# A change to a kernel

A Trainium2 kernel in raw Bass. Each change is traced through the code before it is run; then its result is given, and at the end why.

## The inputs

The reference program's inputs, by name, type and shape:

~~~text
x: float32 [32, 128, 1024]
ctx_4096: float32 [32, 128, 1024]
L0_xattn_Wq: float32 [64, 128]
L0_xattn_bq: float32 [64]
L0_xattn_Wk: float32 [64, 128]
L0_xattn_bk: float32 [64]
L0_xattn_Wv: float32 [128, 128]
L0_xattn_bv: float32 [128]
L0_ffn_weight: float32 [1024, 1024]
L0_ffn_bias: float32 [1024]
L0_ffn_gate_w: float32 [8, 1024]
L0_ffn_in_channel_scale: float32 [8, 1024]
L0_ffn_out_channel_scale: float32 [8, 1024]
L1_xattn_Wq: float32 [1024, 1024]
L1_xattn_bq: float32 [1024]
L1_xattn_Wk: float32 [1024, 1024]
L1_xattn_bk: float32 [1024]
L1_ffn_A: float32 [8, 16, 1024]
L1_ffn_B: float32 [8, 1024, 16]
L1_ffn_Wr: float32 [8, 1024]
L1_ffn_br: float32 [8]
~~~

## The kernel

This version passes the check below. Parts that the changes do not touch are left out, as marked.

~~~python
from contextlib import ExitStack
import concourse.bass as bass
from concourse import mybir
F32 = mybir.dt.float32
F32R = mybir.dt.float32r
ALU = mybir.AluOpType
ACT = mybir.ActivationFunctionType
AX_X = mybir.AxisListType.X
P = 128
HALF = 512
EPS = 1e-5
class Steps:
    def __init__(self, sem, per):
        self.sem, self.per = sem, per
    def begin(self, b):
        self.base, self.n = b * self.per, 0
    def chain(self, engine, instruction):
        self.n += 1
        instruction.then_inc(self.sem, 1)
        engine.wait_ge(self.sem, self.base + self.n)
    def end(self):
        assert self.n == self.per, (self.n, self.per)
def build(nc, x, ctx_, wq0, bq0, wk0, bk0, wv0, bv0, w_ffn, b_ffn, gate, ics, ocs,
          wq1, bq1, wk1, bk1, a1, b1, wr1, br1, out):
    NB, S, D = x.shape
    DQK = wq0.shape[0]
    E = gate.shape[0]
    R = a1.shape[1]
    HR = E * R
    T = D // P
    SCALE1 = float(D) ** -0.5
    LORA = 2.0 * E
    TS = T // 2
    assert S == P and HR == P and 2 * DQK == P and D == 2 * HALF
    top = ExitStack()
    with top:
        def sb(name, shape, dt=F32, stack=top):
            return stack.enter_context(nc.sbuf_tensor(name, shape, dt))
        def sem(name, stack=top):
            return stack.enter_context(nc.semaphore(name))
        ident = sb("ident", [P, P])
        ones = sb("ones", [P, T])
        minus_half = sb("minus_half", [P, 1])
        wqkT = sb("wqkT", [P, P])
        wvT = sb("wvT", [P, P])
        bqk_col = sb("bqk_col", [P, 1])
        bv_col = sb("bv_col", [P, 1])
        signT = sb("signT", [P, T, D], F32R)
        gateT = sb("gateT", [P, T, 32])
        fold = sb("fold", [P, E])
        ics3 = sb("ics3", [96, D], F32R)
        ocs3 = sb("ocs3", [96, D], F32R)
        bias_rows = sb("bias_rows", [P, D])
        with ExitStack() as before:
            wf_first = sb("wf_first", [P, TS, D], F32, before)
            wf_last = sb("wf_last", [P, T - TS, D], F32, before)
        m_hi = sb("m_hi", [P, T, D], F32R)
# ... lines 58 to 63 left out
        SLOTS = 8
        m_ring = sb("m_ring", [P, SLOTS, HALF], F32R)
        m_low = nc.dram_tensor("m_low", [2 * T, P, HALF], F32, kind="Internal").ap()
        key_bias = sb("key_bias", [P, T])
        query_bias = sb("query_bias", [P, D])
        bqbk = sb("bqbk", [P, 1])
        lowT = sb("lowT", [P, T, HR + E])
        bT_hi = sb("bT_hi", [P, D], F32R)
        bT_lo = sb("bT_lo", [P, D], F32R)
        br_rows = sb("br_rows", [P, E])
        with ExitStack() as tmp:
# ... lines 75 to 88 left out
            def of_tile(ft, of_split, of_whole):
                return of_split[:, ft, :, :] if ft < TS else of_whole[:, ft - TS, :, :]
# ... lines 91 to 98 left out
            bank = [tmp.enter_context(nc.psum_tensor(f"setup{i}", [P, HALF], F32)) for i in range(8)]
# ... lines 100 to 123 left out
            def low_stage(ft, cols):
                return m_lo_last[:, ft, cols] if ft < TS else m_hi[:, ft - TS, cols]
# ... lines 126 to 132 left out
            with nc.Block() as block:
                @block.sync
                def _(sp):
# ... lines 136 to 144 left out
                    for n, (kind, i) in enumerate(groups):
                        if kind == "m":
                            ft, h = f_order[i // 2], i % 2
                            sp.wait_ge(copied, sum(g[0] != "sign" for g in groups[:n + 1]))
                            sp.dma_start(m_low[h * T + ft],
                                         low_stage(ft, slice(h * HALF, (h + 1) * HALF)).bitcast(F32)).then_inc(m_stored[ft], 16)
                    for ft in range(T):
                        sp.wait_ge(m_stored[ft], 2 * 16)
                @block.gpsimd
                def _(pool):
                    nc.gpsimd.memset(ident[:, :], 0.0).then_inc(ident_made, 1)
                    pool.wait_ge(ident_made, 1)
                    nc.gpsimd.affine_select(out=ident[:, :], in_=ident[:, :], compare_op=ALU.not_equal, fill=1.0,
                                            base=0, pattern=[[-1, P]], channel_multiplier=1).then_inc(ident_made, 1)
                    nc.gpsimd.memset(ones[:, :], 1.0).then_inc(ones_made, 1)
                    nc.gpsimd.memset(minus_half[:, :], -0.5)
                    nc.gpsimd.memset(gateT[:, :, :], 0.0).then_inc(fold_made, 1)
# ... lines 162 to 167 left out
                def _(act):
                    act.dma_start(a_nat[:, :, :].rearrange("p t d -> p (t d)"),
                                  a1.rearrange("h r d -> (h r) d")).then_inc(low_in, 16)
                    for h in range(E):
                        act.dma_start(b_nat[:, :, h * R:(h + 1) * R],
                                      b1[h].rearrange("(t p) r -> p t r", p=P)).then_inc(low_in, 16)
                    act.dma_start(bq1_col[:, :], bq1.rearrange("(t p) -> p t", p=P), allow_slow_non_contiguous=True).then_inc(bias_in, 16)
                    act.dma_start(bk1_col[:, :], bk1.rearrange("(t p) -> p t", p=P), allow_slow_non_contiguous=True).then_inc(bias_in, 16)
                    n_small = 0
                    for dst, src in (
# ... lines 178 to 203 left out
                def _(dve):
                    def split_keys(n):
                        nat, lo = of_tile(f_order[n], wk_nat_split, wk_nat_whole), of_tile(f_order[n], wk_lo_split, wk_lo_whole)
                        dve.wait_ge(wk_in[n], 16)
                        nc.vector.tensor_copy(wk_hi[n % 2][:, :, :], nat).then_inc(wk_hi_made, 1)
                        dve.wait_ge(wk_hi_made, n + 1)
                        nc.vector.tensor_tensor(lo, nat, wk_hi[n % 2][:, :, :].bitcast(F32), ALU.subtract).then_inc(wk_lo_made, 1)
# ... lines 211 to 218 left out
                    for n, (kind, i) in enumerate(groups):
                        if kind == "sign":
                            continue
                        if (kind, i) == ("m", 0):
                            dve.wait_ge(bias_in, 2 * 16)
                            dve.wait_ge(zeroed, 4)
                            for parts, first, full in ((bq_parts, bq_first, bq1_col), (bk_parts, bk_first, bk1_col)):
                                nc.vector.tensor_copy(parts[:, :, 0], full[:, :]).then_inc(bias_split, 1)
                                nc.vector.tensor_copy(first[:, :, 0], full[:, :]).then_inc(bias_split, 1)
                            dve.wait_ge(bias_split, 4)
                            for parts, full in ((bq_parts, bq1_col), (bk_parts, bk1_col)):
# ... lines 230 to 280 left out
                def _(pe):
                    mm = nc.tensor.matmul
                    pe.wait_ge(ident_made, 2)
                    for n, (kind, i) in enumerate(groups):
                        if n >= 8:
                            by_act = groups[n - 8][0] == "sign"
                            pe.wait_ge(signed if by_act else copied,
                                       sum((g[0] == "sign") == by_act for g in groups[:n - 7]))
                        s = bank[n % 8]
# ... lines 290 to 337 left out
                        elif kind == "bq_rows":
                            lo = of_tile(f_order[i], wk_lo_split, wk_lo_whole)
                            pe.wait_ge(bias_split, 6)
                            for t in range(T):
                                mm(s[0:2, 0:P], bq_parts[:, t, :], wk_hi[i % 2][:, t, :], start=t == 0, stop=False)
                                last = mm(s[0:2, 0:P], bq_first[:, t, :], lo[:, t, :], start=False, stop=t == T - 1)
                        else:
                            pe.wait_ge(copied, sum(g[0] != "sign" for g in groups[:n - i]))
                            last = mm(s[:, :], ones[0:2, 0:1].to_broadcast([2, P]), bq_rows[:, i * HALF:(i + 1) * HALF],
                                      start=True, stop=True)
                        last.then_inc(filled, 1)
        with ExitStack() as shared_memory:
# ... lines 350 to 359 left out
        cT_hi = sb("cT_hi", [P, T, P], F32R)
        cT_lo = sb("cT_lo", [P, T, P], F32R)
        neg_max = sb("neg_max", [P, T])
        prob = [sb(f"prob{i}", [P, D]) for i in range(2)]
        p_hi = [sb(f"p_hi{i}", [P, D], F32R) for i in range(2)]
        p_lo = [sb(f"p_lo{i}", [P, D], F32R) for i in range(2)]
        p_sum = sb("p_sum", [P, D])
        x1 = sb("x1", [P, D])
        kw = x1
        kwT = sb("kwT", [P, T, P])
        den_inv = sb("den_inv", [P, T])
        den_rows = prob[0]
        unread = prob[1]
        res = sb("res", [P, D])
        xnT = sb("xnT", [P, T, P])
        oscale = sb("oscale", [P, D])
        c_val = sb("c_val", [P, D])
        stat = [sb(f"stat{i}", [P, 12]) for i in range(4)]
        mean_var = [sb(f"mean_var{i}", [P, 2]) for i in range(4)]
        neg_mean = [sb(f"neg_mean{i}", [P, 1]) for i in range(4)]
        var_eps = [sb(f"var_eps{i}", [P, 1]) for i in range(4)]
        rstd = [sb(f"rstd{i}", [P, 1]) for i in range(4)]
        shift = [sb(f"shift{i}", [P, 1]) for i in range(4)]
        logit = sb("logit", [P, E])
        r_max = [sb(f"r_max{i}", [P, 1]) for i in range(3)]
        r_bias = sb("r_bias", [P, 1])
        r_exp = [sb(f"r_exp{i}", [P, E]) for i in range(2)]
        r_sum = [sb(f"r_sum{i}", [P, 1]) for i in range(3)]
        r_inv = [sb(f"r_inv{i}", [P, 1]) for i in range(3)]
        route = sb("route", [P, E])
        route3 = sb("route3", [P, 96], F32R)
        route3T = sb("route3T", [96, P], F32R)
        key_sum = sb("key_sum", [P, 1])
        key_col = sb("key_col", [P, 1])
        xn_1 = xn_3 = p_sum
        xn_2 = oscale
        result = oscale
        attn = sb("attn", [P, P])
        gate_parts = attn
        attnT = sb("attnT", [P, P])
        low = sb("low", [P, HR])
        lowT_hi = sb("lowT_hi", [P, P], F32R)
        lowT_lo = sb("lowT_lo", [P, P], F32R)
        def psum(name, shape):
            return top.enter_context(nc.psum_tensor(name, shape, F32))
        scores = [psum(f"scores{i}", [P, D]) for i in range(2)]
        acc = psum("acc", [P, D])
        shared = [psum(f"shared{i}", [P, HALF]) for i in range(2)]
        const_made = sem("const_made")
        c_loaded = sem("c_loaded")
        xn_loaded = sem("xn_loaded")
        x1_loaded = sem("x1_loaded")
        val_loaded = sem("val_loaded")
        stored = sem("stored")
        var_ready = [sem(f"var_ready{i}") for i in range(4)]
        shift_ready = [sem(f"shift_ready{i}") for i in range(4)]
        normed = [sem(f"normed{i}") for i in range(4)]
        cT_done = sem("cT_done")
        qk_done = sem("qk_done")
        doubled = sem("doubled")
        v_done = sem("v_done")
        maxscores_done = sem("maxscores_done")
        kw_unit_done = sem("kw_unit_done")
        m_loaded = [sem(f"m_loaded{i}") for i in range(SLOTS)]
        max_turned = sem("max_turned")
        scores_done = sem("scores_done")
        pv_done = sem("pv_done")
        den_done = sem("den_done")
        den_turned = sem("den_turned")
        kwT_done = sem("kwT_done")
        xnT_done = [None] + [sem(f"xnT_done{i}") for i in (1, 2, 3)]
        gate_done = sem("gate_done")
        gate_parts_ready = sem("gate_parts_ready")
        route_done = sem("route_done")
        routeT_done = sem("routeT_done")
        iscale_done = sem("iscale_done")
        oscale_done = sem("oscale_done")
        ffn_done = sem("ffn_done")
        sc1_done = sem("sc1_done")
        attnT_done = sem("attnT_done")
        att_done = sem("att_done")
        low_done = sem("low_done")
        lowT_done = sem("lowT_done")
        out_done = sem("out_done")
# ... lines 444 to 456 left out
        p_lo_ready = sem("p_lo_ready")
        p_summed = sem("p_summed")
        den_inv_ready = sem("den_inv_ready")
        den_rows_ready = sem("den_rows_ready")
        x1_ready = sem("x1_ready")
        kwT_ready = sem("kwT_ready")
        key_col_ready = sem("key_col_ready")
        xnT_a_ready = [None] + [sem(f"xnT_a_ready{i}") for i in (1, 2, 3)]
# ... lines 465 to 478 left out
        x3_ready = sem("x3_ready")
# ... lines 480 to 491 left out
        KW_UNITS = (4, 5, 7, 8, 11, 12, 13, 14, 16)
        def half(h):
            return slice(h * HALF, (h + 1) * HALF)
        def tile4(buf, h):
            return buf[:, 4 * h:4 * h + 4, :].rearrange("p t c -> p (t c)")
        def nth(per, b, n):
            if isinstance(b, int):
                return max(0, per * min(b, NB - 1) + n)
            return b * per + n
        def iterations(engine, body):
            for k in range(3):
                body(k, True, k >= 1, k >= 2)
            with engine.Fori(3, NB) as k:
                body(k, True, True, True)
            body(NB, False, True, True)
            body(NB + 1, False, False, True)
        with nc.Block() as block:
            @block.sync
            def _(sp):
                def low_unit(u):
                    sp.dma_start(m_ring[:, u % SLOTS, :].bitcast(F32), m_low[u]).then_inc(m_loaded[u % SLOTS], 16)
                def body(k, prepare, attend, chain):
                    b, a, c = k, k - 1, k - 2
                    if chain:
# ... lines 516 to 550 left out
            def _(pool):
                def norm_scale(i, b):
                    pool.wait_ge(var_ready[i], nth(1, b, 1))
                    pool.wait_ge(normed[i], nth(2, b - 1, 2) if i == 3 else nth(1, b - 1, 1))
                    pool_norm[i].begin(b)
                    pool_norm[i].chain(pool, nc.gpsimd.tensor_tensor(rstd[i][:, :], var_eps[i][:, :], minus_half[:, :], ALU.pow))
                    nc.gpsimd.tensor_tensor(shift[i][:, :], neg_mean[i][:, :], rstd[i][:, :], ALU.mult).then_inc(shift_ready[i], 1)
                    pool_norm[i].end()
                def body(k, prepare, attend, chain):
                    b, a, c = k, k - 1, k - 2
                    if chain:
# ... lines 562 to 574 left out
            def _(act):
                def normalize(i, b, to, src):
                    act.wait_ge(shift_ready[i], nth(1, b, 1))
                    nc.scalar.activation(to[:, :], src[:, :], ACT.Identity, bias=shift[i][:, :],
                                         scale=rstd[i][:, :]).then_inc(normed[i], 1)
                def normalize_half(i, b, h, to, src):
                    act.wait_ge(shift_ready[i], nth(1, b, 1))
                    nc.scalar.activation(to[:, half(h)], src[:, half(h)], ACT.Identity, bias=shift[i][:, :],
                                         scale=rstd[i][:, :]).then_inc(normed[i], 1)
                def evict_den(a, h):
                    act.wait_ge(den_turned, nth(2, a, h + 1))
                    act.wait_ge(x1_ready, nth(2, a - 1, 2))
                    nc.scalar.activation(den_rows[:, half(h)], scores[1][:, half(h)], ACT.Identity).then_inc(den_rows_ready, 1)
                def transposed_half(i, c):
                    act.wait_ge(xnT_done[i], nth(2, c, 1))
                    nc.scalar.activation(tile4(xnT, 0), shared[0][:, :], ACT.Identity).then_inc(xnT_a_ready[i], 1)
                def body(k, prepare, attend, chain):
                    b, a, c = k, k - 1, k - 2
                    if chain:
# ... lines 594 to 597 left out
                        act.wait_ge(xnT_done[1], nth(2, c, 2))
                        nc.scalar.activation(tile4(xnT, 1), shared[1][:, :], ACT.Identity).then_inc(xnT_b_ready[1], 1)
                    if chain:
                        act.wait_ge(gate_done, nth(1, c, 1))
# ... lines 602 to 612 left out
                    if chain:
                        for h in range(2):
                            act.wait_ge(y_ready, nth(2, c, h + 1))
                            act.wait_ge(ffn_done, nth(2, c - 1, 2))
                            nc.scalar.activation(tile4(y_hi, h), tile4(xnT, h), ACT.Identity).then_inc(y_hi_ready, 1)
                    if chain:
                        for h in range(2):
                            act.wait_ge(oscale_done, nth(2, c, h + 1))
                            act.wait_ge(stored, nth(16, c - 1, 16))
                            nc.scalar.activation(oscale[:, half(h)], shared[h][:, :], ACT.Identity).then_inc(oscale_ready, 1)
                    if attend:
                        act.wait_ge(kw_unit_done, nth(16, a, 16))
                        nc.scalar.activation(kw[:, half(1)], acc[:, half(1)], ACT.Identity).then_inc(kw_ready, 1)
                    for s in range(T):
                        if chain and s == 1:
                            act.wait_ge(key_col_ready, nth(1, c, 1))
                        if attend:
                            act.wait_ge(scores_done, nth(8, a, s + 1))
                            act.wait_ge(p_lo_ready, nth(8, a, s - 1))
                            act.wait_ge(p_summed, nth(7, a, (-1, 0, 1)[s] if s < 3 else s - 2))
                            nc.scalar.activation(prob[s % 2][:, :], scores[s % 2][:, :], ACT.Exp).then_inc(exp_ready, 1)
                        if chain and s == 4:
                            act.wait_ge(y_lo_ready, nth(2, c, 2))
                            transposed_half(2, c)
                        if attend:
                            act.wait_ge(exp_ready, nth(8, a, s + 1))
                            act.wait_ge(pv_done, nth(8, a, s - 1))
                            nc.scalar.activation(p_hi[s % 2][:, :], prob[s % 2][:, :], ACT.Identity).then_inc(p_hi_ready, 1)
                        if chain and s == 3:
                            act.wait_ge(x2_ready, nth(2, c, 2))
                            normalize(2, c, xn_2, res)
                        if chain and s == 6:
                            act_chain.begin(c)
                            act.wait_ge(s_max_ready, nth(1, c, 1))
                            act_chain.chain(act, nc.scalar.activation(r_bias[:, :], r_max[1][:, :], ACT.Identity, scale=SCALE1))
                            act_chain.end()
                            act.wait_ge(attnT_done, nth(1, c - 1, 1))
                            nc.scalar.activation(attn[:, :], shared[0][:, 0:P], ACT.Exp, bias=r_bias[:, :], scale=SCALE1,
                                                 accum_out=r_sum[1][:, :]).then_inc(attn_ready, 1)
                        if prepare and s == 6:
                            normalize(0, b, xn, xn)
                        if chain and s == 6:
                            act.wait_ge(attnT_done, nth(1, c, 1))
                            act.wait_ge(att_done, nth(2, c - 1, 2))
                            nc.scalar.activation(attnT[:, :], shared[1][:, 0:P], ACT.Identity).then_inc(attnT_ready, 1)
                    if prepare:
                        for h in range(2):
                            act.wait_ge(qk_done, nth(2, b, h + 1))
                            nc.scalar.activation(q_hl[0:DQK, half(h)], scores[0][0:DQK, half(h)], ACT.Identity,
                                                 bias=bqk_col[0:DQK, :]).then_inc(q_hi_ready, 1)
                            nc.scalar.activation(k_hh[DQK:P, half(h)], scores[0][DQK:P, half(h)], ACT.Identity,
                                                 bias=bqk_col[DQK:P, :]).then_inc(k_hi_ready, 1)
                    if prepare:
                        act.wait_ge(cT_done, nth(2, b, 1))
                        act.wait_ge(kw_unit_done, nth(16, b - 1, 16))
# ... lines 668 to 680 left out
                    if prepare:
                        act.wait_ge(v_done, nth(2, b, 1))
                        act.wait_ge(pv_done, nth(8, b - 1, 8))
                        nc.scalar.activation(tile4(v_hi, 0), scores[1][:, half(0)], ACT.Identity).then_inc(v_hi_ready, 1)
                        act.wait_ge(v_done, nth(2, b, 2))
                        nc.scalar.activation(tile4(v_hi, 1), scores[1][:, half(1)], ACT.Identity).then_inc(v_hi_ready, 1)
                    if chain:
                        act.wait_ge(l_max_ready, nth(1, c, 1))
# ... lines 689 to 695 left out
            def _(dve):
# ... lines 697 to 702 left out
                def statistics_first(i, b, src):
                    dve.wait_ge(shift_ready[i], nth(1, b - 1, 1))
                    nc.vector.bn_stats(stat[i][:, 0:6], src[:, half(0)])
                def statistics_rest(steps, i, src):
                    steps.chain(dve, nc.vector.bn_stats(stat[i][:, 6:12], src[:, half(1)]))
                    nc.vector.memset(var_eps[i][:, :], EPS)
                    steps.chain(dve, nc.vector.bn_aggr(mean_var[i][:, :], stat[i][:, :]))
                    nc.vector.tensor_scalar(neg_mean[i][:, :], mean_var[i][:, 0:1], -1.0, None, ALU.mult)
                    nc.vector.tensor_tensor(var_eps[i][:, :], mean_var[i][:, 1:2], var_eps[i][:, :], ALU.add).then_inc(var_ready[i], 1)
                def statistics(steps, i, b, src):
                    statistics_first(i, b, src)
                    statistics_rest(steps, i, src)
                def row_maximum(a, t):
                    dve.wait_ge(maxscores_done, nth(8, a, t + 1))
                    dve.wait_ge(max_turned, nth(1, a - 1, 1))
                    nc.vector.tensor_reduce(neg_max[:, t:t + 1], scores[t % 2][:, :], AX_X, ALU.max,
                                            negate=True).then_inc(row_max, 1)
                def transposed_half(i, c):
                    dve.wait_ge(xnT_done[i], nth(2, c, 2))
                    nc.vector.tensor_copy(tile4(xnT, 1), shared[1][:, :]).then_inc(xnT_b_ready[i], 1)
                def key_remainder(b, h):
                    dve.wait_ge(k_hi_ready, nth(2, b, h + 1))
                    nc.vector.scalar_tensor_tensor(k_l1[DQK:P, half(h)], scores[0][DQK:P, half(h)], bqk_col[DQK:P, :],
                                                   k_hh[DQK:P, half(h)].bitcast(F32), ALU.add,
                                                   ALU.subtract).then_inc(k_ready, 1)
                def x1_half(a, h):
                    dve.wait_ge(den_rows_ready, nth(2, a, h + 1))
                    dve_attend.chain(dve, nc.vector.tensor_tensor(den_rows[:, half(h)], acc[:, half(h)], den_rows[:, half(h)], ALU.mult))
                    nc.vector.scalar_tensor_tensor(x1[:, half(h)], den_rows[:, half(h)], bv_col[:, :], x1[:, half(h)],
                                                   ALU.add, ALU.add).then_inc(x1_ready, 1)
                def y_remainder(c, h):
                    dve.wait_ge(y_hi_ready, nth(2, c, h + 1))
                    dve.wait_ge(ffn_done, nth(2, c - 1, 2))
                    nc.vector.tensor_tensor(tile4(y_lo, h), tile4(xnT, h), tile4(y_hi, h).bitcast(F32),
                                            ALU.subtract).then_inc(y_lo_ready, 1)
                def keys_turned(a, h):
                    dve.wait_ge(sc1_done, nth(1, a - 1, 1))
                    dve.wait_ge(kwT_done, nth(2, a, 2 - h))
                    nc.vector.tensor_tensor(kwT[:, 4 * h:4 * h + 4, :], shared[h][:, :].rearrange("p (t c) -> p t c", t=4),
                                            key_bias[:, 4 * h:4 * h + 4].unsqueeze(2).to_broadcast([P, 4, P]),
                                            ALU.add).then_inc(kwT_ready, 1)
                def half_of_x2(c, h):
                    dve.wait_ge(ffn_done, nth(2, c, h + 1))
                    dve.wait_ge(oscale_ready, nth(2, c, h + 1))
                    dve_chain.chain(dve, nc.vector.tensor_tensor(oscale[:, half(h)], shared[h][:, :], oscale[:, half(h)], ALU.mult))
                    nc.vector.tensor_tensor(res[:, half(h)], res[:, half(h)], oscale[:, half(h)], ALU.add).then_inc(x2_ready, 1)
                def body(k, prepare, attend, chain):
# ... lines 750 to 758 left out
                    if chain:
                        dve.wait_ge(route_done, nth(1, c, 1))
                        nc.vector.tensor_reduce(r_max[0][:, :], shared[0][:, P:P + E], AX_X, ALU.max,
                                                negate=True).then_inc(r_max_ready, 1)
                    if attend:
                        row_maximum(a, 3)
# ... lines 765 to 776 left out
                    if chain:
                        for h in range(2):
                            dve.wait_ge(iscale_done, nth(2, c, h + 1))
                            nc.vector.tensor_tensor(tile4(xnT, h), tile4(xnT, h), shared[h][:, :], ALU.mult).then_inc(y_ready, 1)
                    if attend:
                        row_maximum(a, 6)
# ... lines 783 to 788 left out
                    if attend:
                        dve.wait_ge(max_turned, nth(1, a, 1))
                        for h in range(2):
                            nc.vector.tensor_tensor(
                                q_m[0:T, half(h)].rearrange("r (t j) -> r t j", t=4),
                                scores[0][0:T, 0:P].unsqueeze(1).to_broadcast([T, 4, P]),
                                ident[0:T, 4 * h:4 * h + 4].unsqueeze(2).to_broadcast([T, 4, P]),
                                ALU.mult).then_inc(max_ready, 1)
                    if chain:
                        dve.wait_ge(val_loaded, nth(16, c, 16))
                        dve.wait_ge(sc1_done, nth(1, c - 1, 1))
                        dve_chain.chain(dve, nc.vector.tensor_tensor_reduce(
                            out=unread[:, :], in0=c_val[:, :], in1=query_bias[:, :], scale=1.0, scalar=0.0,
                            op0=ALU.mult, op1=ALU.add, accum_out=key_sum[:, :]))
                        nc.vector.tensor_tensor(key_col[:, :], key_sum[:, :], bqbk[:, :], ALU.add).then_inc(key_col_ready, 1)
                        dve.wait_ge(biased, nth(1, c, 1))
                    for s in range(T):
                        if attend:
                            dve.wait_ge(p_hi_ready, nth(8, a, s + 1))
                            dve.wait_ge(pv_done, nth(8, a, s - 1))
                            nc.vector.tensor_tensor(p_lo[s % 2][:, :], prob[s % 2][:, :], p_hi[s % 2][:, :].bitcast(F32),
                                                    ALU.subtract).then_inc(p_lo_ready, 1)
                            if s == 1:
                                dve.wait_ge(xnT_done[1], nth(2, c, 2))
                                dve.wait_ge(den_done, nth(1, a - 1, 1))
                                nc.vector.tensor_tensor(p_sum[:, :], prob[0][:, :], prob[1][:, :], ALU.add).then_inc(p_summed, 1)
                            if s >= 2:
                                dve.wait_ge(p_summed, nth(7, a, s - 1))
                                nc.vector.tensor_tensor(p_sum[:, :], p_sum[:, :], prob[s % 2][:, :], ALU.add).then_inc(p_summed, 1)
                        if chain and s == 0:
                            half_of_x2(c, 0)
                        if chain and s == 1:
                            half_of_x2(c, 1)
                            dve.wait_ge(x2_ready, nth(2, c, 2))
                            statistics(dve_chain, 2, c, res)
                        if chain and s == 3:
                            transposed_half(2, c)
                        if prepare and s == 3:
                            dve.wait_ge(xn_loaded, nth(16, b, 16))
                            dve_prepare.begin(b)
                            statistics(dve_prepare, 0, b, xn)
                            dve_prepare.end()
                        if chain and s == 4:
                            dve.wait_ge(sc1_done, nth(1, c, 1))
                            nc.vector.tensor_reduce(r_max[1][:, :], shared[0][:, 0:P], AX_X, ALU.max,
                                                    negate=True).then_inc(s_max_ready, 1)
                        if attend and s in (4, 6):
                            keys_turned(a, (6 - s) // 2)
                        if chain and s == 6:
                            dve.wait_ge(attn_ready, nth(1, c, 1))
                            dve_chain.chain(dve, nc.vector.reciprocal(r_inv[1][:, :], r_sum[1][:, :]))
                    if chain:
                        for h in (1, 0):
                            dve.wait_ge(att_done, nth(2, c, 2 - h))
                            nc.vector.scalar_tensor_tensor(res[:, half(h)], shared[h][:, :], r_inv[1][:, :], res[:, half(h)],
                                                           ALU.mult, ALU.add).then_inc(x3_ready, 1)
                    if chain:
                        dve.wait_ge(x3_ready, nth(2, c, 2))
                        statistics(dve_chain, 3, c, res)
                    if attend:
                        dve.wait_ge(den_done, nth(1, a, 1))
                        dve.wait_ge(den_turned, nth(2, a - 1, 2))
                        nc.vector.reciprocal(den_inv[:, :], scores[1][:, 0:T * T].rearrange("p (t e) -> p t e", t=T)[:, :, 0]
                                             ).then_inc(den_inv_ready, 1)
                    if prepare:
                        for h in range(2):
                            dve.wait_ge(q_hi_ready, nth(2, b, h + 1))
                            nc.vector.scalar_tensor_tensor(q_hl[DQK:P, half(h)], scores[0][0:DQK, half(h)], bqk_col[0:DQK, :],
                                                           q_hl[0:DQK, half(h)].bitcast(F32), ALU.add,
                                                           ALU.subtract).then_inc(q_ready, 1)
                        for h in range(2):
                            dve.wait_ge(cT_hi_ready, nth(2, b, h + 1))
                            nc.vector.tensor_tensor(tile4(cT_lo, h), shared[h][:, :], tile4(cT_hi, h).bitcast(F32),
                                                    ALU.subtract).then_inc(cT_lo_ready, 1)
                    if attend:
                        dve.wait_ge(pv_done, nth(8, a, 8))
                        dve.wait_ge(x1_loaded, nth(16, a, 16))
                        x1_half(a, 0)
                    if chain:
                        transposed_half(3, c)
                    if attend:
                        x1_half(a, 1)
                    if attend:
                        dve.wait_ge(x1_ready, nth(2, a, 2))
                        statistics_first(1, a, x1)
                    if chain:
                        dve.wait_ge(low_done, nth(1, c, 1))
                        dve_chain.chain(dve, nc.vector.tensor_tensor(logit[:, :], shared[0][:, HR:HR + E], br_rows[:, :], ALU.add))
                        nc.vector.tensor_reduce(r_max[2][:, :], logit[:, :], AX_X, ALU.max, negate=True).then_inc(l_max_ready, 1)
                    if attend:
                        statistics_rest(dve_attend, 1, x1)
                        dve_attend.end()
                    if chain:
                        dve.wait_ge(l_exp_ready, nth(1, c, 1))
                        dve.wait_ge(lowT_done, nth(1, c - 1, 1))
                        nc.vector.tensor_tensor(low[:, :].rearrange("p (h r) -> p h r", h=E),
                                                shared[0][:, 0:HR].rearrange("p (h r) -> p h r", h=E),
                                                r_exp[1][:, :].unsqueeze(2).to_broadcast([P, E, R]), ALU.mult).then_inc(low_ready, 1)
                        nc.vector.reciprocal(r_inv[2][:, :], r_sum[2][:, :]).then_inc(lora_scale_ready, 1)
                    if prepare:
                        key_remainder(b, 0)
                    if chain:
# ... lines 891 to 911 left out
            def _(pe):
                mm = nc.tensor.matmul
                pe.wait_ge(const_made, 4)
                def transposes(h, src, semaphore):
                    for j in range(4):
                        t = 4 * h + j
                        last = nc.tensor.transpose(shared[h][:, j * P:(j + 1) * P], src[:, t * P:(t + 1) * P], ident[:, :])
                    last.then_inc(semaphore, 1)
                def values(h, a):
                    pe.wait_ge(den_rows_ready, nth(2, a, h + 1))
                    for t in range(4 * h, 4 * h + 4):
                        last = mm(scores[1][:, t * P:(t + 1) * P], xn[:, t * P:(t + 1) * P], wvT[:, :], start=True, stop=True)
                    last.then_inc(v_done, 1)
                def query_scores(a, t):
                    if t == 0:
                        pe.wait_ge(q_ready, nth(2, a, 2))
                        pe.wait_ge(k_ready, nth(2, a, 2))
                        pe.wait_ge(doubled, nth(32, a, 32))
                    elif t == 1:
                        pe.wait_ge(v_ready, nth(2, a, 2))
                    else:
                        pe.wait_ge(row_max, nth(8, a, t - 1))
                    for h in range(2):
                        last = mm(scores[t % 2][:, half(h)], q_hl[:, t * P:(t + 1) * P], k_hh[:, half(h)], start=True, stop=True)
                    last.then_inc(maxscores_done, 1)
                def keys_through_queries(a, units):
                    for u in units:
                        h, f = u // T, u % T
                        if u == 0:
                            pe.wait_ge(x1_ready, nth(2, a - 1, 2))
                            pe.wait_ge(cT_hi_ready, nth(2, a, 2))
                            pe.wait_ge(cT_lo_ready, nth(2, a, 2))
                        mm(acc[:, half(h)], cT_hi[:, f, :], m_hi[:, f, half(h)], start=f == 0, stop=False)
                        mm(acc[:, half(h)], cT_lo[:, f, :], m_hi[:, f, half(h)], start=False, stop=False)
                        pe.wait_ge(m_loaded[u % SLOTS], nth(32, a, 16 * (u // SLOTS + 1)))
                        mm(acc[:, half(h)], cT_hi[:, f, :], m_ring[:, u % SLOTS, :], start=False,
                           stop=f == T - 1).then_inc(kw_unit_done, 1)
                def out_scale(c, h):
                    pe.wait_ge(y_ready, nth(2, c, h + 1))
                    mm(shared[h][:, :], route3T[:, :], ocs3[:, half(h)], start=True, stop=True).then_inc(oscale_done, 1)
                def feed_forward(h, fs):
                    for f in fs:
                        mm(shared[h][:, :], y_hi[:, f, :], signT[:, f, half(h)], start=f == 0, stop=False)
                        last = mm(shared[h][:, :], y_lo[:, f, :], signT[:, f, half(h)], start=False, stop=f == T - 1)
                    if f == T - 1:
                        last.then_inc(ffn_done, 1)
                def key_scores(a, s):
                    if s == 0:
                        pe.wait_ge(max_ready, nth(2, a, 2))
                    elif s == 1:
                        pe.wait_ge(row_max, nth(8, a, 8))
                    else:
                        pe.wait_ge(exp_ready, nth(8, a, s - 1))
                    for h in range(2):
                        mm(scores[s % 2][:, half(h)], k_hh[:, s * P:(s + 1) * P], q_hl[:, half(h)], start=True, stop=False)
                        last = mm(scores[s % 2][:, half(h)], k_l1[:, s * P:(s + 1) * P], q_m[:, half(h)], start=False, stop=True)
                    last.then_inc(scores_done, 1)
                def weigh_values(a, s):
                    if s == 0:
                        pe.wait_ge(kw_ready, nth(2, a, 2))
                        pe.wait_ge(v_ready, nth(2, a, 2))
                    pe.wait_ge(p_hi_ready, nth(8, a, s + 1))
                    pe.wait_ge(p_lo_ready, nth(8, a, s + 1))
                    for v, p, first, end in ((v_hi, p_hi, s == 0, False), (v_lo, p_hi, False, False), (v_hi, p_lo, False, s == T - 1)):
                        for h in range(2):
                            last = mm(acc[:, half(h)], v[:, s, :], p[s % 2][:, half(h)], start=first, stop=end)
                    last.then_inc(pv_done, 1)
                def body(k, prepare, attend, chain):
                    b, a, c = k, k - 1, k - 2
                    for t in range(T):
# ... lines 982 to 997 left out
                        if chain and t == 4:
                            pe.wait_ge(route_ready, nth(1, c, 1))
                            nc.tensor.transpose(shared[1][0:96, 0:P], route3[:, :].bitcast(F32), ident[:, :]).then_inc(routeT_done, 1)
                        if chain and t == 5:
                            pe.wait_ge(routeT_ready, nth(1, c, 1))
# ... lines 1003 to 1013 left out
                        if chain and t == 2:
                            pe.wait_ge(gate_parts_ready, nth(1, c, 1))
                            mm(shared[0][:, P:P + E], gate_parts[:, :], fold[:, :], start=True, stop=True).then_inc(route_done, 1)
                        if chain and t == 6:
                            out_scale(c, 1)
                    if attend:
                        pe.wait_ge(row_max, nth(8, a, 8))
                        nc.tensor.transpose(scores[0][0:T, 0:P], neg_max[:, :], ident[:, :]).then_inc(max_turned, 1)
                    if chain:
                        pe.wait_ge(y_lo_ready, nth(2, c, 1))
# ... lines 1024 to 1035 left out
                    for s in range(T):
# ... lines 1037 to 1042 left out
                        if chain and s == 4:
                            pe.wait_ge(xnT_a_ready[2], nth(1, c, 1))
                            pe.wait_ge(xnT_b_ready[2], nth(1, c, 1))
                            pe.wait_ge(kwT_ready, nth(2, c, 2))
                            pe.wait_ge(key_col_ready, nth(1, c, 1))
                            for f in range(T):
                                mm(shared[0][:, 0:P], xnT[:, f, :], kwT[:, f, :], start=f == 0, stop=False)
                            mm(shared[0][:, 0:P], key_col[:, :].to_broadcast([P, P]), ident[:, :], start=False,
                               stop=True).then_inc(sc1_done, 1)
                        if attend and s == 4:
                            transposes(1, kw, kwT_done)
                        if chain and s == 6:
                            pe.wait_ge(attn_ready, nth(1, c, 1))
                            pe.wait_ge(kwT_ready, nth(2, a, 1))
                            nc.tensor.transpose(shared[1][:, 0:P], attn[:, :], ident[:, :]).then_inc(attnT_done, 1)
                        if attend and s == 6:
                            transposes(0, kw, kwT_done)
                        if chain and s == 7:
                            pe.wait_ge(attnT_ready, nth(1, c, 1))
                            pe.wait_ge(val_loaded, nth(16, c, 16))
                            mm(shared[1][:, :], attnT[:, :], c_val[:, half(1)], start=True, stop=True).then_inc(att_done, 1)
                            pe.wait_ge(kwT_ready, nth(2, a, 2))
                            mm(shared[0][:, :], attnT[:, :], c_val[:, half(0)], start=True, stop=True).then_inc(att_done, 1)
                        if prepare and s == 7:
                            pe.wait_ge(c_loaded, nth(16, b, 16))
                            pe.wait_ge(exp_ready, nth(8, a, 7))
                            for h in range(2):
                                mm(scores[0][:, half(h)], wqkT[:, :], c_in[:, half(h)], start=True, stop=True).then_inc(qk_done, 1)
                        if attend and s == 7:
                            pe.wait_ge(p_summed, nth(7, a, 7))
                            pe.wait_ge(exp_ready, nth(8, a, 8))
                            for t in range(T):
                                last = mm(scores[1][:, t * T:(t + 1) * T], p_sum[:, t * P:(t + 1) * P], ones[:, :], start=True, stop=True)
                            last.then_inc(den_done, 1)
                        if prepare and s == 7:
                            pe.wait_ge(x3_ready, nth(2, c, 2))
                            for h in range(2):
                                transposes(h, c_in, cT_done)
                        if attend:
                            weigh_values(a, s)
                    if attend:
                        pe.wait_ge(den_inv_ready, nth(1, a, 1))
                        for h in range(2):
                            for j in range(4):
                                t = 4 * h + j
                                last = nc.tensor.transpose(scores[1][:, t * P:(t + 1) * P],
                                                           den_inv[:, t:t + 1].to_broadcast([P, P]), ident[:, :])
                            last.then_inc(den_turned, 1)
                    if chain:
                        for h in range(2):
                            pe.wait_ge(normed[3], nth(2, c, h + 1))
                            pe.wait_ge(cT_lo_ready, nth(2, b, h + 1))
                            transposes(h, xn_3, xnT_done[3])
                    if prepare:
                        pe.wait_ge(normed[0], nth(1, b, 1))
                        values(0, a)
                        values(1, a)
                    if chain:
                        pe.wait_ge(xnT_a_ready[3], nth(1, c, 1))
                        pe.wait_ge(xnT_b_ready[3], nth(1, c, 1))
                        for f in range(T):
                            last = mm(shared[0][:, 0:HR + E], xnT[:, f, :], lowT[:, f, :], start=f == 0, stop=f == T - 1)
                        last.then_inc(low_done, 1)
                    if prepare:
                        keys_through_queries(b, range(0, 3))
                    if chain:
                        pe.wait_ge(low_ready, nth(1, c, 1))
                        nc.tensor.transpose(shared[1][:, 0:P], low[:, :], ident[:, :]).then_inc(lowT_done, 1)
                    if prepare:
                        keys_through_queries(b, range(3, KW_UNITS[0]))
                    if chain:
                        pe.wait_ge(lowT_hi_ready, nth(1, c, 1))
                        mm(shared[0][:, :], lowT_hi[:, :], bT_hi[:, half(0)], start=True, stop=False)
                        mm(shared[0][:, :], lowT_hi[:, :], bT_lo[:, half(0)], start=False, stop=False)
                        pe.wait_ge(lowT_lo_ready, nth(1, c, 1))
                        mm(shared[0][:, :], lowT_lo[:, :], bT_hi[:, half(0)], start=False, stop=True).then_inc(out_done, 1)
                        mm(shared[1][:, :], lowT_hi[:, :], bT_hi[:, half(1)], start=True, stop=False)
                        mm(shared[1][:, :], lowT_hi[:, :], bT_lo[:, half(1)], start=False, stop=False)
                        mm(shared[1][:, :], lowT_lo[:, :], bT_hi[:, half(1)], start=False, stop=True).then_inc(out_done, 1)
                iterations(pe, body)
_INS = ['x', 'ctx_4096', 'L0_xattn_Wq', 'L0_xattn_bq', 'L0_xattn_Wk', 'L0_xattn_bk', 'L0_xattn_Wv', 'L0_xattn_bv',
        'L0_ffn_weight', 'L0_ffn_bias', 'L0_ffn_gate_w', 'L0_ffn_in_channel_scale', 'L0_ffn_out_channel_scale',
        'L1_xattn_Wq', 'L1_xattn_bq', 'L1_xattn_Wk', 'L1_xattn_bk', 'L1_ffn_A', 'L1_ffn_B', 'L1_ffn_Wr', 'L1_ffn_br']
def kernel(**inputs):
# ... lines 1127 to 1132 left out
    for name in _INS:
        a = np.ascontiguousarray(inputs[name])
        arrays[f"in_{name}"] = a
        args.append(nc.dram_tensor(f"in_{name}", a.shape, mybir.dt.from_np(a.dtype), kind="ExternalInput").ap())
    args.append(nc.dram_tensor("out_x", inputs["x"].shape, mybir.dt.float32, kind="ExternalOutput").ap())
# ... lines 1138 to 1140 left out
~~~

## The check

Each version is built for the chip and then run in the instruction-level simulator with its race detector on. The run must end, and the outputs must be finite and agree with the reference within bounds. A version can fail by a data race, a semaphore race, a deadlock, NaN or inf, wrong values, a read of memory that it has not written, or a refusal by the build. The simulator fills memory that was never written with NaN and refuses most reads of bytes that still belong to an earlier tile. The race detector takes semaphore waits and drains, with what follows from them, as order. Queue order serves between TensorE's matmuls and transposes, except in the row-tile case below; on another engine it does not order a compute instruction's write after an earlier compute instruction's read, whatever the distance. It also counts as data races, when nothing orders them, two engines on one PSUM bank and 32-partition quadrant, reads included; two matmuls from different row tiles of one tiling mode into one bank and quadrant; and two Pool instructions in which different Q7 cores both read or both write the same 16 partitions, the cores being counted from each operand's start partition. A wait on an engine's compute instruction covers its earlier compute instructions. Most reads of SBUF or PSUM bytes last written under another tensor's name are refused, padding included.

## Change 1, to the kernel above

~~~diff
--- before.py
+++ after.py
@@ -39,7 +39,7 @@
         def sem(name, stack=top):
             return stack.enter_context(nc.semaphore(name))
         ident = sb("ident", [P, P])
-        ones = sb("ones", [P, T])
+        ones = sb("ones", [P, 32])
         minus_half = sb("minus_half", [P, 1])
         wqkT = sb("wqkT", [P, P])
         wvT = sb("wvT", [P, P])
@@ -372,6 +372,7 @@
         unread = prob[1]
         res = sb("res", [P, D])
         xnT = sb("xnT", [P, T, P])
+        den_wide = xnT[:, 0:2, :].rearrange("p t c -> p (t c)")
         oscale = sb("oscale", [P, D])
         c_val = sb("c_val", [P, D])
         stat = [sb(f"stat{i}", [P, 12]) for i in range(4)]
@@ -397,7 +398,7 @@
         attn = sb("attn", [P, P])
         gate_parts = attn
         attnT = sb("attnT", [P, P])
-        low = sb("low", [P, HR])
+        low = attn
         lowT_hi = sb("lowT_hi", [P, P], F32R)
         lowT_lo = sb("lowT_lo", [P, P], F32R)
         def psum(name, shape):
@@ -425,6 +426,8 @@
         scores_done = sem("scores_done")
         pv_done = sem("pv_done")
         den_done = sem("den_done")
+        den_wide_ready = sem("den_wide_ready")
+        den_cols_done = sem("den_cols_done")
         den_turned = sem("den_turned")
         kwT_done = sem("kwT_done")
         xnT_done = [None] + [sem(f"xnT_done{i}") for i in (1, 2, 3)]
@@ -629,7 +632,7 @@
                         if attend:
                             act.wait_ge(scores_done, nth(8, a, s + 1))
                             act.wait_ge(p_lo_ready, nth(8, a, s - 1))
-                            act.wait_ge(p_summed, nth(7, a, (-1, 0, 1)[s] if s < 3 else s - 2))
+                            act.wait_ge(p_summed, nth(6, a, (0, 0, 1)[s] if s < 3 else s - 2))
                             nc.scalar.activation(prob[s % 2][:, :], scores[s % 2][:, :], ACT.Exp).then_inc(exp_ready, 1)
                         if chain and s == 4:
                             act.wait_ge(y_lo_ready, nth(2, c, 2))
@@ -725,6 +728,12 @@
                     nc.vector.scalar_tensor_tensor(k_l1[DQK:P, half(h)], scores[0][DQK:P, half(h)], bqk_col[DQK:P, :],
                                                    k_hh[DQK:P, half(h)].bitcast(F32), ALU.add,
                                                    ALU.subtract).then_inc(k_ready, 1)
+                def denominators_inverse(a):
+                    dve.wait_ge(den_cols_done, nth(1, a, 1))
+                    dve.wait_ge(den_turned, nth(2, a - 1, 2))
+                    nc.vector.reciprocal(den_inv[:, :].rearrange("p (g j) -> p g j", j=2),
+                                         scores[1][:, half(1)][:, 0:2 * P].rearrange("p (j g r) -> p g j r", j=2, g=4)[:, :, :, 0]
+                                         ).then_inc(den_inv_ready, 1)
                 def x1_half(a, h):
                     dve.wait_ge(den_rows_ready, nth(2, a, h + 1))
                     dve_attend.chain(dve, nc.vector.tensor_tensor(den_rows[:, half(h)], acc[:, half(h)], den_rows[:, half(h)], ALU.mult))
@@ -812,8 +821,8 @@
                                 dve.wait_ge(xnT_done[1], nth(2, c, 2))
                                 dve.wait_ge(den_done, nth(1, a - 1, 1))
                                 nc.vector.tensor_tensor(p_sum[:, :], prob[0][:, :], prob[1][:, :], ALU.add).then_inc(p_summed, 1)
-                            if s >= 2:
-                                dve.wait_ge(p_summed, nth(7, a, s - 1))
+                            if 2 <= s < T - 1:
+                                dve.wait_ge(p_summed, nth(6, a, s - 1))
                                 nc.vector.tensor_tensor(p_sum[:, :], p_sum[:, :], prob[s % 2][:, :], ALU.add).then_inc(p_summed, 1)
                         if chain and s == 0:
                             half_of_x2(c, 0)
@@ -847,15 +856,18 @@
                         statistics(dve_chain, 3, c, res)
                     if attend:
                         dve.wait_ge(den_done, nth(1, a, 1))
-                        dve.wait_ge(den_turned, nth(2, a - 1, 2))
-                        nc.vector.reciprocal(den_inv[:, :], scores[1][:, 0:T * T].rearrange("p (t e) -> p t e", t=T)[:, :, 0]
-                                             ).then_inc(den_inv_ready, 1)
+                        nc.vector.tensor_copy(den_wide, scores[1][:, 0:2 * P]).then_inc(den_wide_ready, 1)
                     if prepare:
                         for h in range(2):
+                            if attend and h == 1:
+                                denominators_inverse(a)
                             dve.wait_ge(q_hi_ready, nth(2, b, h + 1))
                             nc.vector.scalar_tensor_tensor(q_hl[DQK:P, half(h)], scores[0][0:DQK, half(h)], bqk_col[0:DQK, :],
                                                            q_hl[0:DQK, half(h)].bitcast(F32), ALU.add,
                                                            ALU.subtract).then_inc(q_ready, 1)
+                    if attend and not prepare:
+                        denominators_inverse(a)
+                    if prepare:
                         for h in range(2):
                             dve.wait_ge(cT_hi_ready, nth(2, b, h + 1))
                             nc.vector.tensor_tensor(tile4(cT_lo, h), shared[h][:, :], tile4(cT_hi, h).bitcast(F32),
@@ -1069,15 +1081,24 @@
                             for h in range(2):
                                 mm(scores[0][:, half(h)], wqkT[:, :], c_in[:, half(h)], start=True, stop=True).then_inc(qk_done, 1)
                         if attend and s == 7:
-                            pe.wait_ge(p_summed, nth(7, a, 7))
+                            pe.wait_ge(p_summed, nth(6, a, 6))
                             pe.wait_ge(exp_ready, nth(8, a, 8))
-                            for t in range(T):
-                                last = mm(scores[1][:, t * T:(t + 1) * T], p_sum[:, t * P:(t + 1) * P], ones[:, :], start=True, stop=True)
+                            for p, first in ((p_sum, True), (prob[1], False)):
+                                for g in range(4):
+                                    last = mm(scores[1][32 * g:32 * g + 32, 0:2 * P], ones[:, :], p[:, g * 2 * P:(g + 1) * 2 * P],
+                                              start=first, stop=not first, tile_position=(0, 32 * g))
                             last.then_inc(den_done, 1)
                         if prepare and s == 7:
                             pe.wait_ge(x3_ready, nth(2, c, 2))
+                            pe.wait_ge(kwT_ready, nth(2, a, 2))
                             for h in range(2):
                                 transposes(h, c_in, cT_done)
+                        if attend and s == 7:
+                            pe.wait_ge(den_wide_ready, nth(1, a, 1))
+                            for j in range(2):
+                                last = nc.tensor.transpose(scores[1][:, HALF + j * P:HALF + (j + 1) * P],
+                                                           den_wide[:, j * P:(j + 1) * P], ident[:, :])
+                            last.then_inc(den_cols_done, 1)
                         if attend:
                             weigh_values(a, s)
                     if attend:
~~~

### Trace

1. Hunks in order.
- `ones` grows from [P, T] to [P, 32].
- `den_wide` is a view of `xnT[:, 0:2, :]`, [128, 256], under the name `xnT`.
- `low` becomes an alias of `attn`, both [128, 128].
- New semaphores `den_wide_ready`, `den_cols_done`.
- ACT: the `p_summed` wait before each Exp goes from 7 per item to 6, offsets `(0, 0, 1)`.
- DVE: new `denominators_inverse`, reading `scores[1]` columns 512..767.
- DVE: the `p_sum` add at s=7 is dropped.
- DVE: a copy of `scores[1][:, 0:256]` into `den_wide` replaces the reciprocal, which moves later.
- PE: denominator matmuls become column-tiled, reading `p_sum` and `prob[1]`; a `kwT_ready` wait is added; two transposes go into `scores[1]` columns 512..767.

2. Constants. D = 1024, T = 8, HALF = 512. `scores[1]` spans two banks: columns 0..511 and 512..1023. In iteration k: b = k, a = k-1, c = k-2.

3. `p_summed` counts. DVE increments at s=1..6, six per item; the add at s brings the count to 6a+s.
- DVE at s=2..6 waits 6a+s-1, its previous add.
- ACT s=0 writes `prob[0]`, last added at s=6 of a-1, count 6a: matches offset 0.
- s=2 waits 6a+1 (the s=1 add read both buffers); s=3 waits 6a+1; s=4 waits 6a+2, the add that read `prob[0]` at s=2; s=7 waits 6a+5, the add that read `prob[1]` at s=5.
- PE waits 6a+6, the last add. Every count lines up.

4. Values of the denominator. With `ones` [128, 32] stationary and `p[:, g*256:(g+1)*256]` moving, partitions 32g..32g+31 hold the key sums of queries g*256+col. Each g is its own quadrant, so `start=True` clears only that quadrant's bits; the Trainium skill, PSUM — Partial Sum Buffer, states that groups in different quadrants of one bank are independent. These are column tiles with row position 0, so the row-tile rule does not bite. `prob[1]` holds s=7 after `exp_ready` 8a+8. After transposing block j, column 32g+r at partition p is query g*256+j*128+p. The view `(j g r) -> g j r` at r=0 writes `den_inv` column 2g+j = t, query t*128+p. The arithmetic equals the old layout.

5. Does anything overwrite `prob[1]` while PE reads it? ACT s=1 of a+1 waits `scores_done` for a+1, a later PE instruction, which covers the matmuls. The DVE write to `unread = prob[1]` in the next iteration comes after DVE's `dve.wait_ge(den_done, nth(1, a, 1))`. Both writers are ordered.

6. Banks of `scores[1]`. The matmuls into bank 0 follow `exp_ready` 8a+8, the ACT read of both banks. The DVE copy waits `den_done`. The transposes into bank 1 wait `den_wide_ready`. `denominators_inverse` waits `den_cols_done`; the `den_turned` transposes that rewrite both banks wait `den_inv_ready`, which also covers the earlier DVE copy. No two engines meet on a bank here.

7. Deadlock? PE at s=7: `den_done`, then waits `x3_ready` (DVE, earlier than the copy, needs `att_done`, issued earlier on PE), then `den_wide_ready`. DVE reaches the copy after `statistics(dve_chain, 3, c, res)`, whose `shift_ready[3]` wait is for c-1. DVE then waits `q_hi_ready` h=0; ACT reaches it after the s=7 `p_hi`, needing `pv_done` 8a+6 and `qk_done`, both issued before the PE wait. `den_cols_done` follows. `weigh_values(a, 7)` needs `p_lo_ready` 8a+8, given inside DVE's loop. No cycle forms.

8. `den_wide`: earlier accessors of `xnT[:, 0:2]`.
- PE `sc1` matmuls at s=4 of c read it; DVE waited `sc1_done` at s=4.
- ACT `transposed_half(2, c)` wrote tile 0; PE waited `xnT_a_ready[2]` before `sc1_done`, so the order follows.
- Iteration 1 has no chain: nothing has touched `xnT`. Iteration 2's users come after DVE's `pv_done` wait or later PE instructions; the exact ACT write at 594–597 is left out.
- Next writer: ACT `transposed_half(3, c)` writes tiles 0..3 after `xnT_done[3]`, issued on PE after the `den_wide` transposes, so the reads are complete. The DVE copy precedes it through `den_wide_ready`. The call sits in left-out lines 668–680, but the function carries its own wait.

9. The added `kwT_ready` wait. In iteration 1 (prepare, attend, no chain) it orders the `cT` transposes after `keys_turned` reads of `shared`. For k=0, a=-1: `nth` gives max(0, -2+2) = 0. It is satisfiable.

10. `low = attn`. The bytes now carry three uses per item c: `gate_parts`, `attn`, `low`.
- DVE writes `low` after `low_done` (PE, later than the `attn` transpose at s=6), so that read is complete. ACT's write of `attn` precedes through `attn_ready`, waited by DVE at s=6.
- PE reads `low` in the `lowT_done` transpose of c.
- ACT's `attn` write for c+1 waits `s_max_ready`, from DVE after `sc1_done` of c+1, a later PE instruction: covered.
- The write of `gate_parts` for c+1: is it after the `low` transpose of c? It is in left-out lines, near ACT's `act.wait_ge(gate_done, nth(1, c, 1))` or DVE lines 750–758. On ACT, the printed waits on `xnT_done[1]` for c+1 and `gate_done` name PE instructions of the next iteration, which come after `lowT_done` of c. On DVE, the end of the previous body handles the result after the `out_done` matmuls, in left-out lines 891–911. The printed ACT waits order it; the writer itself is not printed.

11. Moved reciprocal. `den_inv` is read by the `den_turned` transposes of a-1; the wait `den_turned` 2(a-1)+2 moved with it. It runs once per attended item: inside the prepare loop for k=1..NB-1, and through `attend and not prepare` at k=NB. Inside the prepare loop its DVE neighbours read `scores[0]`, a different tensor and banks. ACT writes `q_hl` from `scores[0]` only, leaving `scores[1]` alone until `evict_den`, which waits `den_turned`.

12. Operands. `ones` is fully set by `memset(ones[:, :], 1.0)`; `ones[0:2, 0:1]` is still in range. Stationary fp32 [128, 32], moving fp32 256 columns, output start partitions 0, 32, 64, 96 equal the tile positions, as the Trainium skill, TensorE: Matmul & The Clock Gate, requires. The copy is PSUM to SBUF on DVE, fp32; all 128 partitions × 256 columns were written by the eight matmuls. Transposes read SBUF fp32 and write 128 columns within bank 1; the reciprocal reads only written columns, one PSUM input, three free dims. SBUF changes by +96 and -512 bytes per partition.

13. Weighing. Counts, layout and bank use close; no cycle was found. The riskiest new access is the DVE copy into `den_wide`, which borrows `xnT`: it is closed behind by `dve.wait_ge(sc1_done, nth(1, c, 1))` and ahead by `act.wait_ge(xnT_done[i], nth(2, c, 1))`. The remaining risk is the unprinted `gate_parts` writer against `low`. The forecast is a pass.

Verdict before the run: it passes the check (chance of passing: 77 in 100).

### Result

The version passed the check. It also gave the right result on a Trainium2 chip.

## Why change 1 passed

A near version failed with a data race:

~~~text
PsumBankConflict: PSUM bank conflict (core 0): PE WRITE(shared0) and the earlier DVE READ(shared0) both use PSUM bank 6, partitions 0-31, and nothing orders them: the earlier instruction is DVE instruction #143 and engine PE is only synchronized with DVE instructions through #142.
Prior Instruction I-2291 : DVE TensorTensor wait:S[kwT_done]>=2 out=[dt.float32@kwT_set:[[1024, 128], [1, 512]]] in=[dt.float32@shared0_set:[[512, 128], [1, 512]], dt.float32@key_bias_set:[[8, 128], [1, 4], [0, 128]]] op=AluOpType.add  update:S[kwT_ready]++1
[cut]
~~~

From that version to this one:

~~~diff
--- before.py
+++ after.py
@@ -1091,4 +1091,5 @@
                         if prepare and s == 7:
                             pe.wait_ge(x3_ready, nth(2, c, 2))
+                            pe.wait_ge(kwT_ready, nth(2, a, 2))
                             for h in range(2):
                                 transposes(h, c_in, cT_done)
~~~

The weak place was the PSUM bank of `shared[0]` in iteration 1 (prepare and attend, no chain). DVE's `keys_turned(a, 0)` at s=6 reads `shared[0]` and brings `kwT_ready` to 2. At s=7 PE's `transposes(0, c_in, cT_done)` writes that bank. The checker's rule: two engines on one bank and quadrant need a semaphore order. The Trainium skill, PSUM — Partial Sum Buffer, agrees that such an overlap raises a collision on the chip.

With chain on, `pe.wait_ge(kwT_ready, nth(2, a, 2))` before the `att_done` matmul gives the order. In iteration 1 that block is skipped, and the `x3_ready` wait with c = -1 asks for 0.

In the original kernel `pe.wait_ge(p_summed, nth(7, a, 7))` named DVE's add at s=7, issued after `keys_turned` at s=6, so it covered the read. The change waits `nth(6, a, 6)`, the add at s=6, which DVE issues just before `keys_turned`.

The message matches: the prior instruction waits `kwT_done>=2`, reads `shared0` and `key_bias`, and updates `kwT_ready`. It is DVE #143, and PE is synchronized only through #142, likely that add. The PE writer is likely the `cT_done` transpose. The added `pe.wait_ge(kwT_ready, nth(2, a, 2))` restores the order.

The trace in hindsight. Step 9 decided it: it placed the `kwT_ready` wait in iteration 1, ordering the `cT` transposes after the `keys_turned` reads of `shared`. It did not name the dropped s=7 add as the lost cover, and step 13 ranked `den_wide` riskiest instead. One detail in step 12 is false: after `[:, :, :, 0]` the reciprocal's input is `p g j`, two free dims and not three; nothing turned on it. Steps 8 and 10 rested partly on left-out lines: the ACT writes into `xnT` and the `gate_parts` writer. The pass settles, for the checker, that those unprinted writers raise no race against `den_wide` or `low`.

To carry over. When a change lowers the count that one engine waits for on another's semaphore, list the instructions the old count also covered, and check each PSUM bank they read in the prologue iterations, where guarded waits are skipped or evaluate to 0.
